# A change to a kernel

A Trainium2 kernel in raw Bass. Each change is traced through the code before it is run; then its result is given, and at the end why.

## The kernel

This version passes the check below. Parts that the changes do not touch are left out, as marked.

~~~python
from contextlib import ExitStack, contextmanager
import concourse.bass as bass
import concourse.mybir as mybir
import numpy as np
from concourse.alu_op_type import AluOpType as OP
ACT = mybir.ActivationFunctionType
AX = mybir.AxisListType
F32 = mybir.dt.float32
BF16 = mybir.dt.bfloat16
I32 = mybir.dt.int32
B, S, D, S2 = 2, 512, 256, 1024
NT = B * S
P = 128
DC = D // P
FF = 1024
FC = FF // P
H = 16
E_, L_, R_ = 6, 100, 16
LN_EPS = 1e-5
BIG = 1e30
FMIN = float(np.finfo(np.float32).min)
ROUND = 12582912.0
FX = 4096.0
FXMAX = 8 * FX - 1
HALF = 0.49998
# ... lines 26 to 42 left out
NVEC = _n
MHA = {
# ... lines 45 to 49 left out
class Tok:
    def __init__(self, ch, n):
        self.ch, self.n = ch, n
class Chan:
    def __init__(self, nc, ctx, name, step=1):
        self.sem, self.step, self.n, self.name = ctx.enter_context(nc.semaphore(name)), step, 0, name
class Prog:
    def __init__(self, nc, ctx, aps):
        self.nc, self.ctx, self.a = nc, ctx, aps
        self.pe, self.dve, self.act, self.pool, self.sp = nc.tensor, nc.vector, nc.scalar, nc.gpsimd, nc.sync
        self.c = {n: Chan(nc, ctx, "s_" + n) for n in ("pe", "dve", "act", "pool")}
        self.inner = {n: Chan(nc, ctx, "l_" + n) for n in ("pe", "dve", "act", "pool")}
        self.d_st = Chan(nc, ctx, "l_dma", 16)
        self.d_st2 = Chan(nc, ctx, "l_dma_2", 16)
        self.waited = {}
    def mark(self, eng, ins):
        ch = self.c[eng]
        ins.then_inc(ch.sem, 1)
        ch.n += 1
        return Tok(ch, ch.n)
    def E(self, ins):
        return self.mark("pe", ins)
    def V(self, ins):
        return self.mark("dve", ins)
    def A(self, ins):
        return self.mark("act", ins)
    def G(self, ins):
        return self.mark("pool", ins)
    def dma_chan(self, name):
        return Chan(self.nc, self.ctx, "d_" + name, 16)
    def dma(self, ch, out, in_, eng=None):
        (eng or self.sp).dma_start(out, in_).then_inc(ch.sem, 16)
        ch.n += 16
        return Tok(ch, ch.n)
    def W(self, eng, *toks):
        todo = list(toks)
        last = {}
        while todo:
            t = todo.pop()
            if isinstance(t, (list, tuple)):
                todo += t
            elif t is not None and t.n > last.get(t.ch.name, (0,))[0]:
                last[t.ch.name] = t.n, t.ch
        for name, (n, ch) in last.items():
            if n > self.waited.get((id(eng), name), 0):
                self.waited[id(eng), name] = n
                eng.wait_ge(ch.sem, n)
    def now(self, *names):
        return [Tok(self.c[n], self.c[n].n) for n in names if self.c[n].n]
    def meet(self, *dma):
        toks = self.now("pe", "dve", "act", "pool")
        for eng in (self.pe, self.dve, self.act, self.pool, self.sp):
            self.W(eng, toks, *dma)
    @contextmanager
    def fori(self, trips):
        self.meet()
        outer, outer_waited, self.c = self.c, self.waited, self.inner
        with self.nc.Fori(0, trips) as i:
            self.waited = {}
            every = list(self.inner.values()) + [self.d_st, self.d_st2]
            for ch in every:
                ch.n = 0
            yield i
            self.meet()
            self.nc.all_engine_barrier(sems_to_clear=range(every[0].sem.num, every[-1].sem.num + 1))
        self.c, self.waited = outer, outer_waited
        self.ring = [None] * 4
def view(t, off, *dims):
    n = int(np.prod(dims))
    ap = t[:, off:off + n]
    if len(dims) == 1:
        return ap
    names = "abcd"[:len(dims)]
    pat = "p (" + " ".join(names) + ") -> p " + " ".join(names)
    return ap.rearrange(pat, **{k: v for k, v in zip(names[1:], dims[1:])})
def decoder(nc, a, stages):
    ctx = ExitStack()
    with ctx:
        def sb(name, cols, dt=F32):
            return ctx.enter_context(nc.sbuf_tensor(name, [P, cols], dt))
        g = Prog(nc, ctx, a)
        g.X = view(sb("resid", DC * NT), 0, DC, NT)
        g.Hn = view(sb("normed", DC * NT), 0, DC, NT)
        g.ctxK = view(sb("ctx_keys", 16 * D), 0, 16, D)
        g.ctxT = view(sb("ctx_feat", DC * B * S2), 0, DC, B * S2)
        g.WA = sb("arena_a", 8192)
        g.WB = sb("arena_b", 8192)
        g.work = sb("work", 19 * 1024)
        g.wst = sb("head_weights", 3 * DC * P + P + 8)
        g.wst2 = sb("head_weights_2", 3 * DC * P)
        g.extra = sb("extra", 2048)
        g.vec = sb("vecs", NVEC)
        g.one = sb("mean_matrix", P)
        g.ones = sb("ones_matrix", P)
        g.iden = sb("identity", P)
        g.small = sb("small", 256)
        g.ps = ctx.enter_context(nc.psum_tensor("ps", [P, 4096], F32))
        g.ring = [None] * 4
        g.ring_i = 0
        g.d_in = g.dma_chan("in")
        g.d_ctx = g.dma_chan("ctx")
        g.d_w = g.dma_chan("w")
        g.d_w2 = g.dma_chan("w2")
        g.d_out = g.dma_chan("out")
        g.d_scr = g.dma_chan("scratch")
        g.dma(g.d_in, g.vec[:, :], a["vecs"])
        g.dma(g.d_in, g.iden[:, :], a["ident"])
        t_in = g.dma(g.d_in, g.X, a["xT"].rearrange("(c p) t -> p c t", p=P))
        g.dma(g.d_ctx, g.ctxK, a["ctx_keys"].rearrange("(k p) d -> p k d", p=P), nc.scalar)
        g.t_ctx = g.dma(g.d_ctx, g.ctxT, a["ctxT"].rearrange("(c p) t -> p c t", p=P), nc.scalar)
        g.V(nc.vector.memset(g.one[:, :], 1.0 / D))
        g.V(nc.vector.memset(g.ones[:, :], 1.0))
        const = sb("constants", 3)
        g.eps, g.ln15, g.e9 = (const[:, j:j + 1] for j in range(3))
        for ap, value in ((g.eps, LN_EPS), (g.ln15, 15 * float(np.log(2.0))), (g.e9, 1e-9)):
            g.V(nc.vector.memset(ap, value))
        g.meet(t_in, g.t_ctx)
        g.resid = [t_in, t_in]
# ... lines 168 to 173 left out
def vcol(g, name, c=0):
    return g.vec[:, VCOL[name] + c:VCOL[name] + c + 1]
def slot(g):
    i = g.ring_i
    g.ring_i = (i + 1) % 4
    g.W(g.pe, g.ring[i])
    return i, g.ps[:, i * 1024:(i + 1) * 1024]
def half(n):
    return slice(n * S, (n + 1) * S)
def layernorm(g, src, dst, ready, sq, tmp, w=None, b=None, put=None):
    one = g.one[:, :]
    im, mean = slot(g)
    iv, var = slot(g)
    t1 = []
    for n in range(B):
        g.W(g.pe, ready[n])
        for c in range(DC):
            mm = g.pe.matmul(mean[:, half(n)], one, src[:, c, half(n)], start=c == 0, stop=c == DC - 1)
        t1.append(g.E(mm))
    t2 = []
    for n in range(B):
        g.W(g.dve, t1[n], ready[n])
        for c in range(DC):
            t = g.V(g.dve.tensor_tensor(dst[:, c, half(n)], src[:, c, half(n)], mean[:, half(n)], OP.subtract))
        t2.append(t)
    g.ring[im] = t2[-1]
    t3 = []
    for n in range(B):
        g.W(g.act, t2[n])
        t3.append(g.A(g.act.activation(sq[:, :, half(n)], dst[:, :, half(n)], ACT.Square)))
    t4 = []
    for n in range(B):
        g.W(g.pe, t3[n])
        for c in range(DC):
            mm = g.pe.matmul(var[:, half(n)], one, sq[:, c, half(n)], start=c == 0, stop=c == DC - 1)
        t4.append(g.E(mm))
    t6 = []
    for n in range(B):
        g.W(g.act, t4[n])
        t5 = g.A(g.act.activation(tmp[:, half(n)], var[:, half(n)], ACT.Ln, bias=g.eps))
        g.W(g.act, t5)
        t6.append(g.A(g.act.activation(tmp[:, half(n)], tmp[:, half(n)], ACT.Exp, scale=-0.5)))
    g.ring[iv] = t6[-1]
    out = []
    for n in range(B):
        g.W(g.dve, t6[n])
        for c in range(DC):
            last = w is None
            o = put(c, n) if last and put is not None else dst[:, c, half(n)]
            t = g.V(g.dve.tensor_tensor(o, dst[:, c, half(n)], tmp[:, half(n)], OP.mult))
            if not last:
                g.W(g.dve, t)
                o = put(c, n) if put is not None else dst[:, c, half(n)]
                t = g.V(g.dve.tensor_scalar(o, dst[:, c, half(n)], vcol(g, w, c), vcol(g, b, c), OP.mult, OP.add))
        out.append(t)
    return tuple(out)
def project(g, wT, src, kts, mts, evac, ready, src_ap=None):
    out = []
    for m in range(mts):
        i, ps = slot(g)
        for n in range(B):
            g.W(g.pe, ready[n] if isinstance(ready, tuple) else ready)
            for k in range(kts):
                rhs = src_ap(k, n) if src_ap else src[:, k, half(n)]
                mm = g.pe.matmul(ps[:, half(n)], wT[:, k, m * P:(m + 1) * P], rhs, start=k == 0, stop=k == kts - 1)
        t = g.E(mm)
        g.ring[i] = evac(m, ps, t)
        out.append(g.ring[i])
    return out
def add_resid(g, bias=None, scale=None):
    toks = []
    def evac(m, ps, t):
        g.W(g.dve, t)
        if bias is None:
            t = g.V(g.dve.tensor_tensor(g.X[:, m, :], ps, g.X[:, m, :], OP.add))
        else:
            t = g.V(g.dve.scalar_tensor_tensor(out=g.X[:, m, :], in0=ps, scalar=vcol(g, bias, m),
                                               in1=g.X[:, m, :], op0=OP.add, op1=OP.add))
        g.resid = [t, t]
        return t
    return evac
def load(g, ch, dst, src, *after):
    g.W(g.sp, *after)
    return g.dma(ch, dst, src)
def l0_attn(g):
    a = g.a
    A, Bt, w = g.WA, g.WB, g.work
    tw = load(g, g.d_w, A[:, :], a["w_l0_attn"])
    W = {n: view(A, i * 512, 2, 256) for i, n in enumerate(("qk", "v", "g", "o"))}
# ... lines 263 to 267 left out
    K = 1024
# ... lines 269 to 276 left out
    t1 = layernorm(g, g.X, hin, g.resid, sq, tmp)
# ... lines 278 to 306 left out
    def ev_qk(m, ps, t):
        g.W(g.act, t)
        g.A(g.act.activation(kk[:, m, :], ps, ACT.Copy))
        return g.A(g.act.activation(sq[:, m, :], ps, ACT.Square))
    tq = project(g, W["qk"], xcf, DC, DC, ev_qk, tx[-1])
    def ev_v(m, ps, t):
        g.W(g.act, t)
        return g.A(g.act.activation(v[:, m, :], ps, ACT.Copy))
    tv = project(g, W["v"], xcf, DC, DC, ev_v, tx[-1])
    for m in range(DC):
        i, ps = slot(g)
# ... lines 318 to 323 left out
        g.ring[i] = t
# ... lines 325 to 331 left out
    def ev_g(m, ps, t):
        g.W(g.act, t)
        return g.A(g.act.activation(gate[:, m, :], ps, ACT.Sigmoid, bias=vcol(g, "L0_attn_g_b", m)))
# ... lines 335 to 357 left out
    def ev_o(m, ps, t):
        g.W(g.act, t)
        return g.A(g.act.activation(ao[:, m, :], ps, ACT.Copy))
    to = project(g, W["o"], gate, DC, DC, ev_o, t)
    tn = layernorm(g, ao, g.Hn, [to[-1]] * 2, sq, tmp, "L0_attn_onorm_w", "L0_attn_onorm_b")
# ... lines 363 to 368 left out
    tn = layernorm(g, x2, h2, [t, t], sq, tmp, "L0_attn_ln2_w", "L0_attn_ln2_b")
# ... lines 370 to 374 left out
        def ev_gate(_, ps, t):
            g.W(g.act, t, ts[m % 2])
            g.tsil = g.A(g.act.activation(sil[m % 2], ps, ACT.Silu))
            return g.tsil
        def ev_up(_, ps, t):
            g.W(g.dve, t, g.tsil)
            ts[m % 2] = g.V(g.dve.tensor_tensor(hid[:, m, :], ps, sil[m % 2], OP.mult))
            return ts[m % 2]
        project(g, Wg[:, :, m * P:(m + 1) * P], h2, DC, 1, ev_gate, tn)
        th = project(g, Wu[:, :, m * P:(m + 1) * P], h2, DC, 1, ev_up, tn)[0]
    def ev_d(m, ps, t):
        g.W(g.dve, t)
        t = g.V(g.dve.scalar_tensor_tensor(out=x2[:, m, :], in0=ps, scalar=vcol(g, "L0_attn_gamma2", m),
                                           in1=x2[:, m, :], op0=OP.mult, op1=OP.add))
        g.W(g.dve, t)
        t2 = g.V(g.dve.tensor_tensor(g.X[:, m, :], g.X[:, m, :], x2[:, m, :], OP.add))
        g.resid = [t2, t2]
        return t
    project(g, Wd, hid, FC, DC, ev_d, th)
def l0_xattn(g):
    w, K = g.work, 1024
    sq, tmp = view(w, 0, 2, NT), view(w, 2 * K, NT)
    hid = [view(w, (3 + 4 * b) * K, 8, S) for b in range(B)]
    t1 = layernorm(g, g.X, g.Hn, g.resid, sq, tmp)
# ... lines 399 to 412 left out
        i, ps = slot(g)
# ... lines 414 to 422 left out
        g.ring[i] = t
        g.resid[b] = t
def l0_ffn(g):
    a, w, K = g.a, g.work, 1024
# ... lines 427 to 430 left out
    WT, WD = view(Bt, 3500, 2, D), view(Bt, 4100, 2, D)
# ... lines 432 to 434 left out
    tw = load(g, g.d_w, AT[0:R_, :], a["l0f_AT"])
# ... lines 436 to 440 left out
    tw = load(g, g.d_w, wtb, a["l0f_wtb"].partition_broadcast(P))
    sq, tmp = view(w, 0, 2, NT), view(w, 2 * K, NT)
    t1 = layernorm(g, g.X, g.Hn, g.resid, sq, tmp)
    g.W(g.pe, tw)
    for c in range(DC):
        i, ps = slot(g)
# ... lines 447 to 457 left out
        i, ps = slot(g)
# ... lines 459 to 465 left out
    PT = view(w, 3 * K, E_, NT)
    prob = [view(w, 9 * K + 1024 * j, n) for j in range(2)]
# ... lines 468 to 473 left out
        i, ps = slot(g)
# ... lines 475 to 489 left out
        tn = g.V(g.dve.tensor_scalar(ng, mx[:, 0:6], -1.0 / 16, None, OP.mult))
# ... lines 491 to 502 left out
        g.ring[i] = te
# ... lines 504 to 523 left out
        i, ps = slot(g)
# ... lines 525 to 551 left out
        g.resid = [u, u]
        return te
    project(g, WD, zb, DC, DC, ev, tuple(tz))
def l1_attn(g):
    a, w, K = g.a, g.work, 1024
    A, Bt = g.WA, g.WB
    tw = load(g, g.d_w, Bt[:, 0:2048], a["w_l1_attn"])
    W = {n: view(Bt, i * 512, 2, 256) for i, n in enumerate(("k", "v", "r", "o"))}
# ... lines 560 to 562 left out
    t1 = layernorm(g, g.X, g.Hn, g.resid, sq, tmp, put=lambda c, n: hp[:, c, n, 1:])
# ... lines 564 to 579 left out
    g.W(g.pe, tw)
    def copy_to(dst, func=ACT.Copy):
        def ev(m, ps, t):
            g.W(g.act, t)
            return g.A(g.act.activation(dst[:, m, :], ps, func))
        return ev
# ... lines 586 to 593 left out
    t0 = g.V(g.dve.memset(pb[:, :, :, 0:1], -BIG))
    t0 = g.V(g.dve.memset(qb[:, :, :, 0:1], 0.0))
# ... lines 596 to 604 left out
    sp, sn = view(A, 4200, 2, B, S), view(g.WB, 4200 - 100, 2, B, S)
# ... lines 606 to 608 left out
    def clamp_exp(dst, t):
        g.W(g.dve, t)
        t = g.V(g.dve.tensor_scalar(dst, dst, -30.0, None, OP.max))
        g.W(g.act, t)
        return g.A(g.act.activation(dst, dst, ACT.Exp))
# ... lines 614 to 650 left out
def l1_xattn(g):
    a, w, K = g.a, g.work, 1024
    A, Bt = g.WA, g.WB
    tw = load(g, g.d_w, Bt[:, 0:1024], a["w_l1_xattn"])
    W = [view(Bt, 0, 2, D), view(Bt, 512, 2, D)]
# ... lines 656 to 663 left out
    prob = [view(w, (7 + j) * K, S2) for j in range(4)]
    PT = [view(w, 11 * K, 8, S), view(w, 15 * K, 8, S)]
# ... lines 666 to 668 left out
    pfree, ptfree, n_u = [None] * 4, [None] * 2, 0
    for hop in range(2):
        def ev(m, ps, t):
            g.W(g.act, t)
            return g.A(g.act.activation(key[:, m, :], ps, ACT.Copy))
# ... lines 674 to 717 left out
    g.resid = [t, t]
def quantize(g, src, dst, tmp, sc, ready, engine=None):
    am, s, inv, al = (sc[:, i:i + 1] for i in range(4))
    g.W(g.dve, ready)
# ... lines 722 to 733 left out
    a, w, K = g.a, g.work, 1024
    A, Bt = g.WA, g.WB
    tw = load(g, g.d_w, A[:, 0:4096], a["w_l1_ffn"])
# ... lines 737 to 744 left out
    t1 = layernorm(g, g.X, g.Hn, g.resid, sq, tmp)
# ... lines 746 to 755 left out
    def ev1(m, ps, t):
        g.W(g.act, t, tb1)
        return g.A(g.act.activation(hid[:, m, :], ps, ACT.Gelu, scale=ss[:, 0:1], bias=b1s[:, m:m + 1]))
# ... lines 759 to 769 left out
    def ev2(m, ps, t):
        g.W(g.dve, t)
        t = g.V(g.dve.tensor_scalar(o[:, m, :], ps, ss[:, 1:2], b2s[:, m:m + 1], OP.mult, OP.add))
        g.W(g.dve, t)
        t2 = g.V(g.dve.tensor_tensor(g.X[:, m, :], g.X[:, m, :], o[:, m, :], OP.add))
        g.resid = [t2, t2]
        return t
    project(g, W2q.rearrange("p (c f) -> p c f", c=FC), hidq.rearrange("p (c t) -> p c t", c=FC), FC, DC, ev2,
            [tq, tw2])
def mha(g, name):
    a, w, K = g.a, g.work, 1024
    cf = MHA[name]
    kind, nh, rows, keys = cf["kind"], cf["heads"], cf["rows"], cf["keys"]
    cross = name.endswith("xattn")
    nk = keys // P
    src = g.ctxT if cross else g.Hn
    kstride = S2 if cross else S
    q = [view(w, h * K, NT) for h in range(nh)]
    kT = view(w, 4 * K, B, keys)
    v = view(w, 6 * K, B, nk, P)
    NP = 3
    prob = [view(w, (8 + j) * K, keys) for j in range(NP)]
    PT = [view(w, (11 + 4 * j) * K, nh, nk, P) for j in range(2)]
    ws = [view(g.wst, 256 * i, 2, P) for i in range(3)]
    bv = g.wst[:, 768:768 + P]
    bqk = g.wst[:, 768 + P:768 + P + 2]
    sm = view(g.small, 0, 64)
    fixed = kind == "fixed"
    A, Bt = g.WA, g.WB
    fx = [view(A, o, K) for o in (0, K, 2 * K, 3 * K, 6 * K, 7 * K)] if fixed else None
    oT = view(A, 0, 8, NT) if not fixed and kind != "grouped" else None
    if fixed:
        oT = view(Bt, 0, 8, NT)
        sgn = [view(A, 4096 + j * 512, 512) for j in range(2)]
        nint = [view(A, 5120 + j * 512, 512).bitcast(I32) for j in range(2)]
    if kind == "grouped":
        G = view(A, 0, B, 4, S2)
        NEG = view(Bt, 0, B, 4, S2)
# ... lines 808 to 815 left out
        oT = None
# ... lines 817 to 829 left out
        oT = None
# ... lines 831 to 840 left out
        oT = g.ctxK.rearrange("p k d -> p (k d)").rearrange("p (g t) -> p g t", t=NT)
    with g.fori(cf["groups"]) as gi:
        g.ring = [None] * 4
        g.ring_i = 0
        tw = g.dma(g.d_st, g.wst[:, 0:768], wsrc[gi])
        tw = g.dma(g.d_st, bqk, a["bqk_" + name][gi])
        tw = g.dma(g.d_st, bv, a["bv_" + name][gi].partition_broadcast(P))
# ... lines 848 to 870 left out
        i, ps = slot(g)
# ... lines 872 to 921 left out
        units = [(b, qt, h) for b in range(B) for qt in range(4) for h in range(nh)]
# ... lines 923 to 925 left out
        n_t = 0
        def nkeys(qt):
            return (qt + 1) * P if cf["causal"] else keys
        def front(u):
# ... lines 930 to 1022 left out
        n_u = len(units)
# ... lines 1024 to 1030 left out
    return oT
def out_project(g, name, oT, wo_at, bias, ready):
    n = MHA[name]["groups"]
    wo = view(wo_at, 0, n, D)
    tw = load(g, g.d_w, wo, g.a["wo_" + name])
    g.W(g.pe, tw)
    project(g, wo, oT, n, DC, add_resid(g, bias), ready)
def norm_for(g):
    w, K = g.work, 1024
    return layernorm(g, g.X, g.Hn, g.resid, view(w, 0, 2, NT), view(w, 2 * K, NT))
def fixed_in_place(g, x, tmp, n_cols, t, pre):
    g.W(g.dve, t)
    t = g.V(g.dve.tensor_scalar(x, x, pre, FXMAX, OP.mult, OP.min))
    g.W(g.dve, t)
    t = g.V(g.dve.tensor_scalar(x, x, -FXMAX, None, OP.max))
    g.W(g.act, t)
    t = g.A(g.act.activation(tmp, x, ACT.Sign))
    g.W(g.dve, t)
    ti = tmp.bitcast(I32)
    t = g.V(g.dve.scalar_tensor_tensor(out=ti, in0=tmp, scalar=-HALF, in1=x, op0=OP.mult, op1=OP.add))
    g.W(g.dve, t)
    return g.V(g.dve.tensor_scalar(x, ti, 1.0 / FX, None, OP.mult))
class Stages:
    pass
ATTEND_AGE = dict(scores=0, max=1, exp=2, mult=3, turn=4, pv=5, put=6)
def attend(g, c, old, new, hook=None):
    T, n_u = {}, c.units
    done = lambda name, i: T.get((name, i))
    def due(stage):
        i = step - ATTEND_AGE[stage]
        return i, (new if i >= 0 else old) and i < n_u
    n_turn = [0]
    for step in range(n_u if new else ATTEND_AGE["put"]):
        if hook:
            hook(step, T, done)
        i, on = due("exp")
        if on:
            p = c.prob[i % c.NP][:, 0:c.keys(i)]
            g.W(g.act, done("max", i))
            T["exp", i] = g.A(g.act.activation(p, p, ACT.Exp, scale=-1.0, bias=c.minmax[:, i % 8:i % 8 + 1],
                                               accum_out=c.sums[:, i % 8:i % 8 + 1]))
        i, on = due("put")
        if on:
            g.W(g.act, done("pv", i), done("mult", i))
            T["put", i] = g.A(g.act.activation(c.out(i), c.o_psum[i % 2][:, 0:c.dh], ACT.Copy,
                                               scale=c.recip[:, i % 8:i % 8 + 1]))
        i, on = due("mult")
        if on:
            g.W(g.dve, done("exp", i), done("put", i - 8))
            T["mult", i] = g.V(g.dve.reciprocal(c.recip[:, i % 8:i % 8 + 1], c.sums[:, i % 8:i % 8 + 1]))
            if c.mult is not None:
                p = c.prob[i % c.NP][:, 0:c.keys(i)]
                T["mult", i] = g.V(g.dve.tensor_tensor(p, p, c.mult(i), OP.mult))
        i, on = due("max")
        if on:
            n = c.keys(i)
            g.W(g.dve, done("scores", i), done("turn", i - c.NP), done("exp", i - 8))
            T["max", i] = g.V(g.dve.tensor_tensor_reduce(c.prob[i % c.NP][:, 0:n], c.s_psum[i % c.NS][:, 0:n], c.add(i),
                                                         -1.0, BIG * 3e8, OP.add, OP.min,
                                                         c.minmax[:, i % 8:i % 8 + 1]))
        i, on = due("scores")
        if on:
            g.W(g.pe, done("max", i - c.NS))
            T["scores", i] = g.E(c.scores(i, c.s_psum[i % c.NS], T))
        i, on = due("turn")
        if on:
            n = c.keys(i)
            g.W(g.pe, done("mult", i) or done("exp", i))
            for o in range(0, n, S):
                z = n_turn[0] % 2
                n_turn[0] += 1
                nt = (min(n, o + S) - o) // P
                g.W(g.pe, T.get(("turn_free", z)))
                for kt in range(nt):
                    mm = g.pe.transpose(c.t_psum[z][:, kt * P:(kt + 1) * P],
                                        c.prob[i % c.NP][:, o + kt * P:o + (kt + 1) * P], g.iden[:, :])
                t = T["turn", i] = g.E(mm)
                dst = c.PT[i % 2][:, o // P:o // P + nt, :].rearrange("p k t -> p (k t)")
                g.W(g.act, t, done("pv", i - 2))
                T["turn_free", z] = T["turned", i] = g.A(g.act.activation(dst, c.t_psum[z][:, 0:nt * P], ACT.Copy))
        i, on = due("pv")
        if on:
            nt = c.keys(i) // P
            g.W(g.pe, done("turned", i), done("put", i - 2))
            if c.before_v:
                c.before_v(i, T)
            for kt in range(nt):
                mm = g.pe.matmul(c.o_psum[i % 2][:, 0:c.dh], c.PT[i % 2][:, kt, :], c.v(i, kt),
                                 start=kt == 0, stop=kt == nt - 1)
            T["pv", i] = g.E(mm)
    return T
def thin_heads(g, name):
    a, w, K = g.a, g.work, 1024
    grouped = name == "L2_xattn"
    keys, causal = (S2, False) if grouped else (S, True)
    nk, NK, dh = keys // P, B * keys, D // H
    src = g.ctxT if grouped else g.Hn
    ROWS = 6 * dh
    scr_q = g.nc.dram_tensor("parts_q_" + name, (3, D + dh, NT), BF16, kind="Internal").ap()
    scr_k = g.nc.dram_tensor("parts_k_" + name, (3, D + dh, NK), BF16, kind="Internal").ap()
    W = [view(g.extra, 512 * j, 2, D) for j in range(4)]
    bv, bqk = g.wst[:, 0:D], g.wst[:, D:D + 4]
    load(g, g.d_w, g.extra[:, 0:2048], a["w_" + name])
    load(g, g.d_w, bqk, a["bqk_" + name])
    tw = load(g, g.d_w, bv, a["bv_" + name].partition_broadcast(P))
    if grouped:
        G, NEG = view(g.WA, 0, B, 4, S2), view(g.WB, 0, B, 4, S2)
# ... lines 1138 to 1142 left out
        bias = [view(g.WB, (1 + z) * S, S) for z in range(2)]
# ... lines 1144 to 1154 left out
    QP = view(w, 7 * K, 3, DC, NT // 2).bitcast(BF16)
    KP = view(w, 10 * K, 3, DC, NK // 2).bitcast(BF16)
    g.ring = [None] * 4
    rest = [view(w, 4 * K + j * S, S) for j in range(6)]
    rest_free = [None] * 3
    n_c = 0
    t_parts = {}
    for part, wj, x, n_tok, dst in (("q", 0, g.Hn, NT, QP), ("k", 1, src, NK, KP)):
# ... lines 1163 to 1194 left out
        for j in range(3):
            g.dma(g.d_scr, scr[j, 0:D].rearrange("(c p) t -> p c t", p=P), dst[:, j])
            t_scr = g.dma(g.d_scr, scr[j, D:D + dh], dst[0:dh, j, 0])
    if grouped:
        g.W(g.dve, tG)
# ... lines 1200 to 1203 left out
        g.W(g.dve, t)
    for k0 in range(0, B * nk, 4):
        i, ps = slot(g)
        for j in range(4):
            for c in range(DC):
                mm = g.pe.matmul(ps[:, j * D:(j + 1) * D], src[:, c, (k0 + j) * P:(k0 + j + 1) * P], W[2][:, c, :],
                                 start=c == 0, stop=c == 1)
        g.W(g.dve, g.E(mm))
        tv = g.ring[i] = g.V(g.dve.tensor_tensor(v[:, k0:k0 + 4, :], ps.rearrange("p (k d) -> p k d", k=4),
                                                 bv.unsqueeze(1).broadcast_to([P, 4, D]), OP.add))
    g.meet(t_scr, tG)
    qs = [view(w, 4 * K + z * S, S).bitcast(BF16) for z in range(2)]
    ks = [view(w, (5 + z) * K, K).bitcast(BF16) for z in range(2)]
    vh = [view(g.wst2, 256 * z, B * nk, dh) for z in range(2)]
    O = view(w, 7 * K, 8, D)
    c = Stages()
    c.units, c.NP, c.NS, c.dh = 2 * B * 4, 4, 2, dh
    c.prob = [view(w, (9 + j) * K, keys) for j in range(4)]
    c.PT = [view(w, (13 + j) * K, nk, P) for j in range(2)]
    c.s_psum = [g.ps[:, z * 1024:(z + 1) * 1024] for z in range(2)]
    c.t_psum = [g.ps[:, (4 + z) * S:(5 + z) * S] for z in range(2)]
    c.o_psum = [g.ps[:, (6 + z) * S:(7 + z) * S] for z in range(2)]
    c.minmax, c.sums, c.recip = (g.small[:, 8 * j:8 * j + 8] for j in range(3))
    where = lambda i: (i % 16 // 8, i % 8 // 4, i % 4)
    c.keys = lambda i: (i % 4 + 1) * P if causal else keys
    def fetch(ch, z, head):
        f0 = head * dh
        for blk, jq, jk in ((0, 0, 0), (1, 1, 0), (2, 2, 0), (3, 0, 1), (4, 1, 1), (5, 0, 2)):
            r = slice(blk * dh, (blk + 1) * dh)
            g.dma(ch, qs[z][r, 0:NT], scr_q[jq, bass.ds(f0, dh), :])
            t = g.dma(ch, ks[z][r, 0:NK], scr_k[jk, bass.ds(f0, dh), :])
        if not grouped:
            t = g.dma(ch, slope[z], a["slopes"][bass.ds(head, 1)].partition_broadcast(P))
        return t
    def iteration(pair, old, new, ch0=None, ch1=None):
        if grouped:
            c.add = lambda i: NEG[:, where(i)[1], where(i)[2], :]
            c.mult = lambda i: G[:, where(i)[1], where(i)[2], :]
        else:
            c.add = lambda i: bias[where(i)[0]][:, S - c.keys(i):S]
            c.mult = None
        def scores(i, ps, T):
            h, b, qt = where(i)
            n = c.keys(i)
            q0 = b * S + qt * P
            if i == 8:
                g.W(g.pe, T["set1"])
            for o in range(0, n, S):
                e_ = min(n, o + S)
                mm = g.pe.matmul(ps[:, o:e_], qs[h][0:ROWS, q0:q0 + P], ks[h][0:ROWS, b * keys + o:b * keys + e_],
                                 start=True, stop=True)
            return mm
        c.scores = scores
        c.v = lambda i, kt: vh[where(i)[0]][:, where(i)[1] * nk + kt, :]
        def before_v(i, T):
            if i in (0, 8):
                g.W(g.pe, T["vh", where(i)[0]])
        c.before_v = before_v
        def out(i):
            h, b, qt = where(i)
            head = (2 * pair if i >= 0 else 2 * pair - 2) + h
            return O[:, b * 4 + qt, bass.ds(head * dh, dh)]
        c.out = out
        def hook(step, T, done):
            if not new:
                return
            if step == 0:
                T["set1"] = fetch(ch1, 1, 2 * pair + 1)
            if step == 2 and not grouped:
                g.W(g.pool, T["set1"], done("max", -1))
                T["bias1"] = g.G(g.pool.tensor_scalar(bias[1], rel, slope[1], 1.0, OP.mult, OP.mult))
            if step == 9 and not grouped:
                g.W(g.dve, T["bias1"])
            if step in (0, 6):
                z = int(step == 6)
                g.W(g.act, done("pv", -1))
                T["vh", z] = g.A(g.act.activation(vh[z], v[:, :, bass.ds((2 * pair + z) * dh, dh)], ACT.Copy))
            if step == 9:
                g.W(g.sp, done("scores", 7), T.get("bias1"), first_bias if not old else None)
                T["set0"] = fetch(ch0, 0, 2 * pair + 2)
            if step == 12 and not grouped:
                g.W(g.pool, T["set0"], done("max", 7))
                T["bias0"] = g.G(g.pool.tensor_scalar(bias[0], rel, slope[0], 1.0, OP.mult, OP.mult))
        T = attend(g, c, old, new, hook)
        if new:
            g.W(g.pe, T["set0"])
    g.W(g.sp, t_scr)
    t0 = fetch(g.d_w, 0, 0)
    g.W(g.pe, t0)
    first_bias = None
    if not grouped:
        g.W(g.pool, t0)
        first_bias = g.G(g.pool.tensor_scalar(bias[0], rel, slope[0], 1.0, OP.mult, OP.mult))
        g.W(g.dve, first_bias)
    iteration(0, False, True, g.d_w, g.d_w2)
    with g.fori(H // 2 - 1) as i:
        iteration(i + 1, True, True, g.d_st, g.d_st2)
    iteration(H // 2, True, False)
    g.meet()
    oT = view(w, 9 * K, DC, NT)
    for m in range(DC):
        i, ps = slot(g)
        for qt in range(8):
            mm = g.pe.transpose(ps[:, qt * P:(qt + 1) * P], O[:, qt, m * P:(m + 1) * P], g.iden[:, :])
        g.W(g.act, g.E(mm))
        t = g.ring[i] = g.A(g.act.activation(oT[:, m, :], ps, ACT.Copy))
    project(g, W[3], oT, DC, DC, add_resid(g, name + ("_wo_b" if grouped else "_b_proj")), t)
def norm_for_at(g, off):
    w, K = g.work, 1024
    return layernorm(g, g.X, g.Hn, g.resid, view(w, off, 2, NT), view(w, off + 2 * K, NT))
def fixed_attention(g, oT):
    a, w, K, A = g.a, g.work, 1024, g.WA
    nh, rows, nk, G = 2, 64, S // P, MHA["L2_attn"]["groups"]
    q = [[view(w, (4 * s + h) * K, NT) for h in range(nh)] for s in range(2)]
    kT = [view(w, (4 * s + 2) * K, NT) for s in range(2)]
    v = [view(w, (4 * s + 3) * K, B, nk, P) for s in range(2)]
    NE, NA, NS = 16, 8, 4
    ex = [view(w, 8 * K + j * S, S) for j in range(NE)]
    total = [view(w, 16 * K + j * S, S) for j in range(2)]
    diag = [view(w, 17 * K + j * S, S) for j in range(2)]
    sign = [view(w, 18 * K + j * S, S) for j in range(2)]
    attn = [view(A, j * S, S) for j in range(NA)]
    score = [view(A, (8 + j) * S, S).bitcast(I32) for j in range(NS)]
    whole = [view(A, (12 + j) * S, S).bitcast(I32) for j in range(2)]
    oy, osign = view(A, 14 * S, S), view(A, 15 * S, S)
    py, psign = ([view(g.extra, (2 * x + j) * S, S) for j in range(2)] for x in range(2))
    weights = [g.wst[:, 0:768], g.wst2[:, 0:768]]
    step_col, minus_half = g.small[:, 0:1], g.small[:, 1:2]
    recip = [g.small[:, 8 + 8 * j:12 + 8 * j] for j in range(2)]
    bank = [g.ps[:, i * S:(i + 1) * S] for i in range(8)]
    s_bank, r_bank, o_bank, p_bank = bank[0:3], bank[3:5], bank[5], bank[6:8]
    tiles = [(s, b, h, kt) for s in range(2) for b in range(B) for h in range(nh) for kt in range(nk)]
    n_t, per = len(tiles), B * nh * nk
    AGE = dict(scores=0, trunc=1, clip=2, exp=3, add=4, sum=5, diag=6, R=7, norm=11, int=12, conv=13, pv=15,
               out=17, osign=18, oint=19, oput=20)
    def chunk(s, what, n, z, ready):
        W = [view(weights[s], 256 * i, 2, P) for i in range(3)]
        ps = p_bank[z]
        g.W(g.pe, chunk.psum_free[z])
        if what == "v":
            for j in range(4):
                for c in range(DC):
                    k0 = n * S + j * P
                    mm = g.pe.matmul(ps[:, j * P:(j + 1) * P], g.Hn[:, c, k0:k0 + P], W[2][:, c, :],
                                     start=c == 0, stop=c == 1)
        else:
            for c in range(DC):
                mm = g.pe.matmul(ps, W[what == "k"][:, c, :], g.Hn[:, c, half(n)], start=c == 0, stop=c == 1)
        t = g.E(mm)
        yield
        g.W(g.act, t, chunk.free[z])
        g.A(g.act.activation(py[z], ps, ACT.Copy, scale=FX))
# ... lines 1356 to 1370 left out
        chunk.free[z] = t
        yield t
    QK, V_ = [("q", 0), ("k", 0), ("q", 1), ("k", 1)], [("v", 0), ("v", 1)]
    def chunks(s, which, ready):
        running, toks = [], []
# ... lines 1376 to 1387 left out
        g.projected = toks
    def chunks_step(r, toks):
        t = next(r)
        if isinstance(t, Tok):
            toks.append(t)
        return t
    def body(first, old, new, fetch_even=None, fetch_odd=None):
        chunk.psum_free, chunk.free = [None] * 2, [None] * 2
        T, running = {}, {}
        done = lambda name, i: T.get((name, i))
        plan = {0: ("v0", 0, V_, None),
                4: ("qk1", 1, QK, None),
                16: ("v1", 1, V_, lambda: done("pv", -1)),
                20: ("qk0", 0, QK, lambda: done("qk", per - 1))} if new else {}
        def due(stage):
            i = step - AGE[stage]
            return i, (new if i >= 0 else old) and i < n_t
        def head_due(stage):
            i, on = due(stage)
            return i // nk, on and i % nk == nk - 1
        for step in range(n_t if new else AGE["oput"] + 1):
# ... lines 1409 to 1454 left out
                T["add", i] = g.G(g.pool.tensor_tensor(total[u % 2], in0, ex[i % NE], OP.add))
# ... lines 1456 to 1524 left out
    wsrc = a["w_L2_attn"]
    def fetch(ch, s, group):
        def go(after=None):
            g.W(g.sp, after)
            return g.dma(ch, weights[s], wsrc[group])
        return go
# ... lines 1531 to 1538 left out
    chunk.psum_free, chunk.free = [None] * 2, [None] * 2
    for _ in chunks(0, QK, lambda: None):
# ... lines 1541 to 1545 left out
    wo = view(w, 0, G, D)
    tw = load(g, g.d_w, wo, a["wo_L2_attn"])
# ... lines 1548 to 1552 left out
    oT = view(g.WB, 0, 8, NT)
    wo, tw = fixed_attention(g, oT)
# ... lines 1555 to 1557 left out
    g.ring = [None] * 4
    def ev(m, ps, t):
        g.W(g.act, t)
        t = t0 = g.A(g.act.activation(y[:, m, :], ps, ACT.Identity, bias=vcol(g, "L2_attn_b_proj", m)))
        t = fixed_in_place(g, y[:, m, :], z[:, m, :], NT, t, FX)
        g.W(g.dve, t)
        t = g.V(g.dve.tensor_tensor(g.X[:, m, :], g.X[:, m, :], y[:, m, :], OP.add))
        g.resid = [t, t]
        return t0
    project(g, wo, oT, 8, DC, ev, None)
def l2_xattn(g):
    thin_heads(g, "L2_xattn")
def l2_ffn(g):
    a, w, K = g.a, g.work, 1024
    M = 64
    Bt = g.WB
    win, w1, w2, wo = view(Bt, 0, 2, M), view(Bt, 128, FF), view(Bt, 1200, FC, M), view(Bt, 1800, D)
# ... lines 1575 to 1577 left out
    tw = load(g, g.d_w, wo[0:M], a["l2f_wout"])
    t1 = norm_for(g)
# ... lines 1580 to 1583 left out
    def thin(wT, rhs, kts, dst, bias, ready):
        i, ps = slot(g)
        for n in range(B):
            g.W(g.pe, ready)
            for k in range(kts):
                mm = g.pe.matmul(ps[0:M, half(n)], wT[:, k, :], rhs[:, k, half(n)], start=k == 0, stop=k == kts - 1)
        t = g.E(mm)
        g.W(g.act, t)
        t = g.ring[i] = g.A(g.act.activation(dst[0:M], ps[0:M], ACT.Identity, bias=vcol(g, bias)[0:M]))
        return t
    t = thin(win, g.Hn, DC, s, "L2_ffn_bin_", t1)
    for m in range(FC):
        i, ps = slot(g)
        g.W(g.pe, t)
        for n in range(B):
            mm = g.pe.matmul(ps[:, half(n)], w1[0:M, m * P:(m + 1) * P], s[0:M, half(n)], start=True, stop=True)
        tp = g.E(mm)
        g.W(g.act, tp)
        th = g.ring[i] = g.A(g.act.activation(hid[:, m, :], ps, ACT.Relu, bias=vcol(g, "L2_ffn_b1", m)))
    t = thin(w2, hid, FC, g2, "L2_ffn_b2", th)
    ev = add_resid(g, "L2_ffn_bout")
    for m in range(DC):
        i, ps = slot(g)
        g.W(g.pe, t)
        for n in range(B):
            mm = g.pe.matmul(ps[:, half(n)], wo[0:M, m * P:(m + 1) * P], g2[0:M, half(n)], start=True, stop=True)
        g.ring[i] = ev(m, ps, g.E(mm))
def l3_attn(g):
    thin_heads(g, "L3_attn")
def l3_xattn(g):
    norm_for(g)
    oT = mha(g, "L3_xattn")
    out_project(g, "L3_xattn", oT, g.WB, "L3_xattn_bo", None)
def ternary(g, src, dst, tmp, sc, ready):
    n = P * 2048
    am, s, inv, al = (sc[:, i:i + 1] for i in range(4))
    g.W(g.dve, ready)
    t = g.V(g.dve.tensor_reduce(am, src, AX.X, OP.add, apply_absolute_value=True))
    g.W(g.pool, t)
    t = g.G(g.pool.partition_all_reduce(al, am, P, bass.bass_isa.ReduceOp.add))
    g.W(g.dve, t)
    t = g.V(g.dve.tensor_scalar(s, al, 1.0 / n, 1e-8, OP.mult, OP.max))
    g.W(g.dve, t)
    t = g.V(g.dve.reciprocal(inv, s))
    g.W(g.dve, t)
    t = g.V(g.dve.tensor_scalar(tmp, src, inv, ROUND, OP.mult, OP.add))
    g.W(g.dve, t)
    t = g.V(g.dve.tensor_scalar(tmp, tmp, ROUND, 1.0, OP.subtract, OP.min))
    g.W(g.dve, t)
    return g.V(g.dve.tensor_scalar(dst, tmp, -1.0, None, OP.max))
def l3_ffn(g):
    a, w, K = g.a, g.work, 1024
    A = g.WA
    tw = load(g, g.d_w, A[:, 0:4096], a["w_l3_ffn"])
    W1, W2 = A[:, 0:2048], A[:, 2048:4096]
    sc = [view(g.small, 4 * i, 4) for i in range(2)]
    tw1 = ternary(g, W1, W1, A[:, 4096:6144], sc[0], tw)
    tw2 = ternary(g, W2, W2, A[:, 6144:8192], sc[1], tw)
    t1 = norm_for(g)
    hid = view(w, 4 * K, FC, NT)
    def ev1(m, ps, t):
        g.W(g.act, t)
        return g.A(g.act.activation(hid[:, m, :], ps, ACT.Gelu, bias=vcol(g, "L3_ffn_b1", m)))
# ... lines 1647 to 1650 left out
STAGES = [l0_attn, l0_xattn, l0_ffn, l1_attn, l1_xattn, l1_ffn, l2_attn, l2_xattn, l2_ffn, l3_attn, l3_xattn, l3_ffn]
def kxm(w):
    k, m = w.shape
    return np.ascontiguousarray(w.reshape(k // P, P, m).transpose(1, 0, 2))
def head_pack(w, rows, dh):
    k = w.shape[0]
    out = np.zeros((k, H, rows), w.dtype)
    out[:, :, :dh] = w.reshape(k, H, dh)
    return out.reshape(k, H * rows)
def lay_out(i):
# ... lines 1661 to 1672 left out
    V = np.zeros((P, NVEC), f)
# ... lines 1674 to 1682 left out
    def packs(*ws):
        return np.concatenate([kxm(np.ascontiguousarray(w)).reshape(P, -1) for w in ws], axis=1)
# ... lines 1685 to 1695 left out
    o["rank"] = np.tile(np.arange(E_, 0, -1, dtype=f), (P, 1))
# ... lines 1697 to 1704 left out
    M = 64
    o["l2f_win"] = kxm(i["L2_ffn_Win"])
    w1, w2 = np.zeros((M, M, 16), f), np.zeros((M, 16, M), f)
    for m in range(M):
        w1[m, m], w2[m, :, m] = i["L2_ffn_W1"][m], i["L2_ffn_W2"][m]
    o["l2f_w1"] = w1.reshape(M, FF)
    o["l2f_w2"] = kxm(w2.reshape(FF, M))
    o["l2f_wout"] = np.ascontiguousarray(i["L2_ffn_Wout"])
    wqkv = i["L2_attn_w_qkv"].reshape(3, 1024, D)
    wa, ba = i["L3_attn_W_attn"].reshape(D, 3, D), i["L3_attn_b_attn"].reshape(3, D)
    heads = {
        "L2_attn": ([wqkv[j].T for j in range(3)], [z1024] * 3, i["L2_attn_w_proj"].T),
        "L2_xattn": ([i[f"L2_xattn_w{n}_k"] for n in "qkv"], [i[f"L2_xattn_w{n}_b"] for n in "qkv"], i["L2_xattn_wo_k"]),
        "L3_attn": ([wa[:, j] for j in range(3)], [ba[j] for j in range(3)], i["L3_attn_W_proj"]),
        "L3_xattn": ([i["L3_xattn_W" + n].T for n in "qkv"], [i["L3_xattn_b" + n] for n in "qkv"], i["L3_xattn_Wo"].T),
    }
    for n, (ws, bs, wo) in heads.items():
        if MHA[n]["dh"] == 16:
            o["w_" + n] = packs(*ws, wo)
            o["bqk_" + n] = np.concatenate([x.reshape(2, P).T for x in bs[:2]], axis=1)
            o["bv_" + n] = np.ascontiguousarray(bs[2])
            continue
        G, rows, dh = MHA[n]["groups"], MHA[n]["rows"], MHA[n]["dh"]
        wp = [kxm(head_pack(w, rows, dh)).reshape(P, DC, G, P) for w in ws]
        ahead = 2 if n == "L2_attn" else 0
        o["w_" + n] = np.zeros((G + ahead, P, 3 * DC * P), f)
        o["w_" + n][:G] = np.stack(wp).transpose(3, 1, 0, 2, 4).reshape(G, P, 3 * DC * P)
        bp = [head_pack(b[None], rows, dh).reshape(G, P) for b in bs]
        o["bqk_" + n] = np.ascontiguousarray(np.stack(bp[:2], axis=2))
        o["bv_" + n] = np.ascontiguousarray(bp[2])
        o["wo_" + n] = kxm(np.ascontiguousarray(head_pack(np.ascontiguousarray(wo.T), rows, dh).T))
    j = np.arange(S)[None, :] - (S - P) - np.arange(P)[:, None]
    o["rel"] = np.where(j <= 0, j, -1e30).astype(f)
    o["causal"] = np.where(j <= 0, 0, -1e30).astype(f)
    start = 2.0 ** (-2.0 ** (-(np.log2(H) - 3)))
    o["slopes"] = np.array([start * start ** h for h in range(H + 1)], f)
    return o
def kernel(**inputs):
    import concourse.bacc as bacc
    from concourse.bass_utils import run_bass_kernel_spmd
    arrays = lay_out({k: np.asarray(v) for k, v in inputs.items()})
    nc = bacc.Bacc("TRN2", target_bir_lowering=False, num_devices=1)
    a = {n: nc.dram_tensor("in_" + n, x.shape, mybir.dt.from_np(x.dtype), kind="ExternalInput").ap()
         for n, x in arrays.items()}
    a["out"] = nc.dram_tensor("out_x", (D, NT), F32, kind="ExternalOutput").ap()
    decoder(nc, a, range(len(STAGES)))
    r = run_bass_kernel_spmd(nc, [{"in_" + k: v for k, v in arrays.items()}], core_ids=[0])
    return np.ascontiguousarray(r.results[0]["out_x"].T).reshape(B, S, D)
~~~

## The check

Each version is built for the chip and then run in the instruction-level simulator with its race detector on. The run must end, and the outputs must be finite and agree with the reference within bounds. A version can fail by a data race, a semaphore race, a deadlock, NaN or inf, wrong values, a read of memory that it has not written, or a refusal by the build. The simulator fills memory that was never written with NaN and refuses most reads of bytes that still belong to an earlier tile. The race detector takes semaphore waits and drains, with what follows from them, as order. Queue order serves between TensorE's matmuls and transposes, except in the row-tile case below; on another engine it does not order a compute instruction's write after an earlier compute instruction's read, whatever the distance. It also counts as data races, when nothing orders them, two engines on one PSUM bank and 32-partition quadrant, reads included; two matmuls from different row tiles of one tiling mode into one bank and quadrant; and two Pool instructions in which different Q7 cores both read or both write the same 16 partitions, the cores being counted from each operand's start partition. A wait on an engine's compute instruction covers its earlier compute instructions. Most reads of SBUF or PSUM bytes last written under another tensor's name are refused, padding included.

## Change 1, to the kernel above

~~~diff
--- before.py
+++ after.py
@@ -136,7 +136,7 @@
         g.WB = sb("arena_b", 8192)
         g.work = sb("work", 19 * 1024)
         g.wst = sb("head_weights", 3 * DC * P + P + 8)
-        g.wst2 = sb("head_weights_2", 3 * DC * P)
+        g.wst2 = sb("head_weights_2", 3 * DC * P + P + 8)
         g.extra = sb("extra", 2048)
         g.vec = sb("vecs", NVEC)
         g.one = sb("mean_matrix", P)
@@ -1052,7 +1052,7 @@
     return g.V(g.dve.tensor_scalar(x, ti, 1.0 / FX, None, OP.mult))
 class Stages:
     pass
-ATTEND_AGE = dict(scores=0, max=1, exp=2, mult=3, turn=4, pv=5, put=6)
+ATTEND_AGE = dict(scores=0, max=1, exp=2, mult=3, turn=4, pv=5, put=6, finish=7)
 def attend(g, c, old, new, hook=None):
     T, n_u = {}, c.units
     done = lambda name, i: T.get((name, i))
@@ -1060,7 +1060,7 @@
         i = step - ATTEND_AGE[stage]
         return i, (new if i >= 0 else old) and i < n_u
     n_turn = [0]
-    for step in range(n_u if new else ATTEND_AGE["put"]):
+    for step in range(n_u if new else ATTEND_AGE["finish"]):
         if hook:
             hook(step, T, done)
         i, on = due("exp")
@@ -1108,6 +1108,16 @@
                 dst = c.PT[i % 2][:, o // P:o // P + nt, :].rearrange("p k t -> p (k t)")
                 g.W(g.act, t, done("pv", i - 2))
                 T["turn_free", z] = T["turned", i] = g.A(g.act.activation(dst, c.t_psum[z][:, 0:nt * P], ACT.Copy))
+        i, on = due("finish")
+        if on and c.finish and c.finish(i):
+            tile, dst = c.finish(i)
+            z = n_turn[0] % 2
+            n_turn[0] += 1
+            g.W(g.pe, done("put", i), T.get(("turn_free", z)))
+            for qt in range(4):
+                mm = g.pe.transpose(c.t_psum[z][:, qt * P:(qt + 1) * P], tile[:, qt, :], g.iden[:, :])
+            g.W(g.act, g.E(mm))
+            T["turn_free", z] = g.A(g.act.activation(dst, c.t_psum[z], ACT.Copy))
         i, on = due("pv")
         if on:
             nt = c.keys(i) // P
@@ -1217,10 +1227,10 @@
     vh = [view(g.wst2, 256 * z, B * nk, dh) for z in range(2)]
     O = view(w, 7 * K, 8, D)
     c = Stages()
-    c.units, c.NP, c.NS, c.dh = 2 * B * 4, 4, 2, dh
-    c.prob = [view(w, (9 + j) * K, keys) for j in range(4)]
-    c.PT = [view(w, (13 + j) * K, nk, P) for j in range(2)]
-    c.s_psum = [g.ps[:, z * 1024:(z + 1) * 1024] for z in range(2)]
+    c.units, c.NP, c.NS, c.dh, c.finish = 2 * B * 4, 8, 2048 // keys, dh, None
+    c.prob = [view(w, (9 + j) * K, keys) for j in range(8)]
+    c.PT = [view(w, (17 + j) * K, nk, P) for j in range(2)]
+    c.s_psum = [g.ps[:, z * keys:(z + 1) * keys] for z in range(c.NS)]
     c.t_psum = [g.ps[:, (4 + z) * S:(5 + z) * S] for z in range(2)]
     c.o_psum = [g.ps[:, (6 + z) * S:(7 + z) * S] for z in range(2)]
     c.minmax, c.sums, c.recip = (g.small[:, 8 * j:8 * j + 8] for j in range(3))
@@ -1308,6 +1318,135 @@
         g.W(g.act, g.E(mm))
         t = g.ring[i] = g.A(g.act.activation(oT[:, m, :], ps, ACT.Copy))
     project(g, W[3], oT, DC, DC, add_resid(g, name + ("_wo_b" if grouped else "_b_proj")), t)
+def wide_heads(g, name):
+    a, w, K = g.a, g.work, 1024
+    nh, rows, nk, G = 2, 64, S // P, MHA[name]["groups"]
+    q = [[view(w, (4 * s + h) * K, NT) for h in range(nh)] for s in range(2)]
+    kT = [view(w, (4 * s + 2) * K, NT) for s in range(2)]
+    v = [view(w, (4 * s + 3) * K, B, nk, P) for s in range(2)]
+    O = [[view(w, 8 * K + (2 * s + b) * S, 4, P) for b in range(B)] for s in range(2)]
+    weights = [g.wst[:, 0:898], g.wst2[:, 0:898]]
+    causal, wo, oT = view(g.WB, 0, S), view(g.WB, S, G, D), view(g.WA, 0, G, NT)
+    c = Stages()
+    c.units, c.NP, c.NS, c.dh, c.before_v, c.mult = 2 * B * nh * 4, 8, 2, 64, None, None
+    c.prob = [view(w, 10 * K + j * S, S) for j in range(8)]
+    c.PT = [view(w, 14 * K + j * S, nk, P) for j in range(2)]
+    bank = [g.ps[:, z * S:(z + 1) * S] for z in range(8)]
+    c.s_psum, c.t_psum, c.o_psum, p_bank = bank[0:2], bank[2:4], bank[4:6], bank[6:8]
+    c.minmax, c.sums, c.recip = (g.small[:, 8 * j:8 * j + 8] for j in range(3))
+    units = [(s, b, h, qt) for s in range(2) for b in range(B) for h in range(nh) for qt in range(4)]
+    per = c.units // 2
+    c.keys = lambda i: (i % 4 + 1) * P
+    c.add = lambda i: causal[:, S - c.keys(i):S]
+    def fetch(ch, s, group, *after):
+        g.W(g.sp, *after)
+        return g.dma(ch, weights[s], a["w_" + name][group])
+    def project_group(s, T):
+        W = [view(weights[s], 256 * j, 2, P) for j in range(3)]
+        bv, bqk = weights[s][:, 768:896], weights[s][:, 896:898]
+        free, out = [None] * 2, []
+        for n_c, (what, n) in enumerate([("q", 0), ("k", 0), ("q", 1), ("k", 1), ("v", 0), ("v", 1)]):
+            ps = p_bank[n_c % 2]
+            g.W(g.pe, free[n_c % 2])
+            if what == "v":
+                for j in range(4):
+                    for x in range(DC):
+                        k0 = n * S2 + j * P
+                        mm = g.pe.matmul(ps[:, j * P:(j + 1) * P], g.ctxT[:, x, k0:k0 + P], W[2][:, x, :],
+                                         start=x == 0, stop=x == 1)
+            else:
+                src, t0 = (g.Hn, n * S) if what == "q" else (g.ctxT, n * S2)
+                for x in range(DC):
+                    mm = g.pe.matmul(ps, W[what == "k"][:, x, :], src[:, x, t0:t0 + S], start=x == 0, stop=x == 1)
+            t = g.E(mm)
+            yield
+            if what == "q":
+                g.W(g.dve, t)
+                for h in range(nh):
+                    r = slice(h * rows, (h + 1) * rows)
+                    t = g.V(g.dve.tensor_scalar(q[s][h][r, half(n)], ps[r], bqk[r, 0:1], 0.125, OP.add, OP.mult))
+            elif what == "k":
+                g.W(g.act, t)
+                t = g.A(g.act.activation(kT[s][:, half(n)], ps, ACT.Identity, bias=bqk[:, 1:2]))
+            else:
+                g.W(g.dve, t)
+                t = g.V(g.dve.tensor_tensor(v[s][:, n], ps.rearrange("p (k d) -> p k d", k=4),
+                                            bv.unsqueeze(1).broadcast_to([P, 4, P]), OP.add))
+            free[n_c % 2] = t
+            out.append(t)
+            yield
+        T["projected", s] = out
+    def iteration(first, old, new, ch0=None, ch1=None):
+        running = []
+        def scores(i, ps, T):
+            s, b, h, qt = units[i]
+            n, q0 = c.keys(i), b * S + qt * P
+            if i == per:
+                g.W(g.pe, T["projected", 1])
+            return g.pe.matmul(ps[:, 0:n], q[s][h][:, q0:q0 + P], kT[s][:, b * S:b * S + n], start=True, stop=True)
+        c.scores = scores
+        c.v = lambda i, kt: v[units[i % c.units][0]][:, units[i % c.units][1], kt,
+                                                     units[i % c.units][2] * rows:(units[i % c.units][2] + 1) * rows]
+        def out(i):
+            s, b, h, qt = units[i % c.units]
+            return O[s][b][:, qt, h * rows:(h + 1) * rows]
+        c.out = out
+        def finish(i):
+            s, b, h, qt = units[i % c.units]
+            if (h, qt) != (1, 3):
+                return None
+            return O[s][b], oT[:, (first if i >= 0 else first - 2) + s, half(b)]
+        c.finish = finish
+        def hook(step, T, done):
+            if not new:
+                return
+            if step == 0:
+                T["w0"] = fetch(ch0, 0, first + 2)
+                running.append(project_group(1, T))
+            if step == per:
+                T["w1"] = fetch(ch1, 1, first + 3, g.now("pe", "dve", "act"))
+                g.W(g.pe, T["w0"])
+                g.W(g.dve, T["w0"])
+                g.W(g.act, T["w0"])
+                running.append(project_group(0, T))
+            if step == 2 or step == per + 6:
+                g.W(g.dve, done("pv", -1 if step == 2 else per - 1), done("scores", per - 1))
+            for r in list(running):
+                if step in (per + 1, per + 2, per + 3):
+                    g.W(g.dve, done("scores", per - 1))
+                    g.W(g.act, done("scores", per - 1))
+                if next(r, "end") == "end":
+                    running.remove(r)
+            if step == 6:
+                g.W(g.dve, done("pv", -1))
+            if step == per + 6:
+                g.W(g.dve, done("pv", per - 1))
+        T = attend(g, c, old, new, hook)
+        if new:
+            for e in (g.pe, g.dve, g.act):
+                g.W(e, T["w1"])
+        for r in running:
+            for _ in r:
+                pass
+    tc = load(g, g.d_w2, causal, a["causal"])
+    tw = load(g, g.d_w2, wo, a["wo_" + name])
+    t0, t1 = fetch(g.d_w, 0, 0), fetch(g.d_scr, 1, 1)
+    tn = layernorm(g, g.X, g.Hn, g.resid, view(w, 12 * K, 2, NT), view(w, 14 * K, NT))
+    for s in range(2):
+        for h in range(nh):
+            z = g.G(g.pool.memset(q[s][h], 0.0))
+    g.meet(tn, tw, t0, t1)
+    first_group = {}
+    for _ in project_group(0, first_group):
+        pass
+    g.W(g.pe, first_group["projected", 0])
+    iteration(0, False, True, g.d_w, g.d_w2)
+    with g.fori(G // 2 - 1) as i:
+        iteration(2 * i + 2, True, True, g.d_st, g.d_st2)
+    iteration(G, True, False)
+    g.ring = [None] * 4
+    g.W(g.pe, g.now("act", "dve"))
+    project(g, wo, oT, G, DC, add_resid(g, name + "_bo"), None)
 def norm_for_at(g, off):
     w, K = g.work, 1024
     return layernorm(g, g.X, g.Hn, g.resid, view(w, off, 2, NT), view(w, off + 2 * K, NT))
@@ -1327,7 +1466,7 @@
     whole = [view(A, (12 + j) * S, S).bitcast(I32) for j in range(2)]
     oy, osign = view(A, 14 * S, S), view(A, 15 * S, S)
     py, psign = ([view(g.extra, (2 * x + j) * S, S) for j in range(2)] for x in range(2))
-    weights = [g.wst[:, 0:768], g.wst2[:, 0:768]]
+    weights = [g.wst[:, 0:898], g.wst2[:, 0:898]]
     step_col, minus_half = g.small[:, 0:1], g.small[:, 1:2]
     recip = [g.small[:, 8 + 8 * j:12 + 8 * j] for j in range(2)]
     bank = [g.ps[:, i * S:(i + 1) * S] for i in range(8)]
@@ -1611,9 +1750,7 @@
 def l3_attn(g):
     thin_heads(g, "L3_attn")
 def l3_xattn(g):
-    norm_for(g)
-    oT = mha(g, "L3_xattn")
-    out_project(g, "L3_xattn", oT, g.WB, "L3_xattn_bo", None)
+    wide_heads(g, "L3_xattn")
 def ternary(g, src, dst, tmp, sc, ready):
     n = P * 2048
     am, s, inv, al = (sc[:, i:i + 1] for i in range(4))
@@ -1726,12 +1863,11 @@
             continue
         G, rows, dh = MHA[n]["groups"], MHA[n]["rows"], MHA[n]["dh"]
         wp = [kxm(head_pack(w, rows, dh)).reshape(P, DC, G, P) for w in ws]
-        ahead = 2 if n == "L2_attn" else 0
-        o["w_" + n] = np.zeros((G + ahead, P, 3 * DC * P), f)
-        o["w_" + n][:G] = np.stack(wp).transpose(3, 1, 0, 2, 4).reshape(G, P, 3 * DC * P)
+        o["w_" + n] = np.zeros((G + 2, P, 3 * DC * P + P + 2), f)
+        o["w_" + n][:G, :, :768] = np.stack(wp).transpose(3, 1, 0, 2, 4).reshape(G, P, 3 * DC * P)
         bp = [head_pack(b[None], rows, dh).reshape(G, P) for b in bs]
-        o["bqk_" + n] = np.ascontiguousarray(np.stack(bp[:2], axis=2))
-        o["bv_" + n] = np.ascontiguousarray(bp[2])
+        o["w_" + n][:G, :, 768:896] = bp[2][:, None, :]
+        o["w_" + n][:G, :, 896:898] = np.stack(bp[:2], axis=2)
         o["wo_" + n] = kxm(np.ascontiguousarray(head_pack(np.ascontiguousarray(wo.T), rows, dh).T))
     j = np.arange(S)[None, :] - (S - P) - np.arange(P)[:, None]
     o["rel"] = np.where(j <= 0, j, -1e30).astype(f)
~~~

### Trace

1. Hunks in order.
 - `g.wst2` grows from 768 to 904 columns.
 - `ATTEND_AGE` gains `finish=7`, and the drain range goes from 6 to 7 steps.
 - `attend` gains a finish stage: PE transposes into `t_psum[z]`, then an ACT copy into `dst`.
 - `thin_heads`: `NP` goes 4 to 8, `NS` becomes `2048 // keys`, `PT` moves to 17K, `s_psum` is sized by `keys`.
 - New `wide_heads`: uses `work` 0 to 15K, `WA` (oT), `WB` (causal, wo), `wst`, `wst2`, `small`, all eight PSUM banks, channels d_w, d_w2, d_scr, d_st, d_st2.
 - `fixed_attention`: weight tiles become 898 columns.
 - `l3_xattn` calls `wide_heads`; `norm_for`, `mha` and `out_project` go from it.
 - `lay_out`: `w_` arrays become (G+2, P, 898) with biases inside; `bqk_` and `bv_` vanish for the wide stages.

2. Space. Printed columns: 2048+2048+4096+4096+8192+8192+19456+904+904+2048+128·3+256+3 = 52627, or 210508 bytes. The Trainium skill gives about 208 KiB usable, which leaves about 2,300 bytes, about 580 columns, for `vecs`. `NVEC` is left out, so the total cannot be closed; growth is only 544 bytes. No finding.

3. `lay_out` and the L2 weights. `np.stack(wp).transpose(3, 1, 0, 2, 4)` is (G, P, 3, DC, P), 768 columns per row. `bp[2][:, None, :]` broadcasts into 768:896, and the stacked (G, P, 2) into 896:898. `weights[s]` in `fixed_attention` is 898 wide on both tiles, equal to `wsrc[group]`. Is `a["bqk_" + name]` still needed? Printed readers are `mha`, now uncalled in the printed stages, and `thin_heads`, whose arrays are written in the `dh == 16` branch. Closed.

4. `thin_heads`. Grouped: `prob` spans 9K to 17K, `PT` 17K to 19K, exactly the end of `work` (19·1024). O holds 7K to 9K. Earlier users such as KP (10K to 16K) are cut off by `g.meet(t_scr, tG)`. NS is 2 for 1024 keys and 4 for 512; both fill columns 0 to 2047, banks 0 to 3, while `t_psum` has banks 4 and 5. With 16 units, i % 8 and i % 4 stay consistent for negative i. `done("turn", i - 8)` is None for i below 8 in an old iteration, but the meet at each loop edge orders that reuse. The seventh drain step issues nothing: unit 0 has `new` False. `c.finish` is None there. Closed.

5. The finish stage. In `wide_heads`, units 7, 15, 23, 31 finish. Unit 7's finish comes at step 14; unit 31's at step 6 of the next iteration as i = -1, group `first - 2 + 1`. Does the transpose race with the puts? `g.W(g.pe, done("put", i), ...)` waits on an ACT instruction, which covers the earlier puts of that tile. A later put into O follows the ACT copy that waited on the transposes. `oT` is 8·1024 columns if G is 8, all of `WA`. Index range: `first` runs 0, 2, 4, 6, then 8 for the drain, so groups 0 to 7 are written. The range holds.

6. Entry of `wide_heads`. `causal` and `wo` are loaded into `WB` without an after-token. Earlier readers of `WB` in `thin_heads` (rel, bias) precede its last `g.meet()`, which includes SP; afterwards only `O`, `oT`, `extra` and `X` are printed as used. `wst` and `wst2` readers there also precede that meet. Pool memsets touch 0 to 2K and 4K to 6K, disjoint from O (7K to 9K) and oT (9K to 11K). The layernorm scratch is 12K to 15K. No race here.

7. Weight buffer 0, first iteration. Who reads `wst`? After `g.meet(tn, tw, t0, t1)` comes `for _ in project_group(0, first_group)`. PE reads `W = [view(weights[s], 256 * j, 2, P) ...]` with s = 0, for q, k, q, k, v, v: matmul operands in `wst` 0:768. DVE reads `bqk[r, 0:1]` and `bv`, ACT reads `bqk[:, 1:2]`, all in `wst` 768:898.
 Then `g.W(g.pe, first_group["projected", 0])`: PE alone waits. Next `iteration(0, False, True, g.d_w, g.d_w2)` enters `attend`, whose first act at step 0 is `hook`, which runs `T["w0"] = fetch(ch0, 0, first + 2)`.
 That is `g.W(g.sp, *after)` with `after` empty, then `g.dma(ch, weights[0], a["w_" + name][2])`, a write of columns 0:898 of `wst` issued from SP.

8. Does anything else order that write after the reads? SP's last wait is the meet before `project_group`, so it knows nothing of those matmuls, tensor_scalars or activations. The waits in `project_group` are on PE, DVE and ACT. No fori sits between: the first `self.meet()` of the fori comes after iteration 0. A wait on PE holds PE, not SP. By the Trainium skill the engines run in parallel and synchronise only through semaphores, and a DMA's wait happens on the issuing sequencer before dispatch; here there is none. So the DMA write of `wst` is unordered against the PE, DVE and ACT reads of `wst`. This is a write-after-read data race, on every schedule.

9. The loop iterations. In fori trip 0, `first` = 2, the step-0 fetch into buffer 0 follows the entry meet, and the group-0 projection of the former iteration (steps 16 to 28) precedes it. Trip 2 is alike through the closing meet and barrier. The step-16 fetch of buffer 1 takes `g.now("pe", "dve", "act")`, and the group-1 generator ends by step 12, so that one is ordered. Only iteration 0's first fetch lacks the order. Last group index: 6 + 3 = 9, inside G + 2 = 10.

10. Other overlaps. Group-1 projection writes `v[1]` at step 9, while pv of unit -1 is issued at step 4 and waited on by DVE at step 6. Group 0 writes `q[0]` at step 17 after a wait on `scores` 15, and `v[0]` from step 25 after a wait on pv 15 at step 22. Banks 6 and 7 are guarded by `free`. The causal view: `S - n + x - (S - P) - p = x - qt·P - p`, which is the right mask; ctx keys at `n * S2 + j * P` cover the first 512, enough for a causal mask. No value fault seen; `MHA` and the older q scale are left out.

11. Weighing. The space sum cannot be closed but grew little. Each other access is ordered by a quoted wait. The one certain fault is in step 8: the prefetch of group 2 into `wst` at step 0 of `iteration(0, ...)` against group 0's projection. The forecast is that the race detector reports a data race on `head_weights` between the SP DMA write and the projection's reads.

Verdict before the run: it fails with a data race (chance of passing: 4 in 100).

### Result

The version failed with a data race.

~~~text
RaceCondition: Single-core race (core 0)
READ(head_weights) without proper synchronization with prior op WRITE(head_weights) that updates d_w to 1216, but this READ only waited on d_w >= 1200. The prior op is SDMA packets on HWDGE queue of SP (qSPDynamicHW) engines 0,1,2,3,4,5,6,7,8,9,10,11,12,13,14,15 (#494 on engine 0).
Prior Instruction I-7536 :  SP DMACopy wait:S[s_pe]>=412 out=[dt.float32@head_weights_set:[[904, 128], [1, 898]]] in=[dt.float32@in_w_L3_xattn_set+229888:[[898, 128], [1, 898]]] queue=qSPDynamicHW mode=Copy oob_is_err=True cce_op=AluOpType.bypass single_packet=False ant_dge_precooked=True  update:S[d_w]+=16
Current Instruction I-7493 :  PE Matmult wait:S[s_pe]>=412 out=[dt.float32@ps_set+3072:[[4096, 128], [1, 512]]] in=[dt.float32@normed_set:[[2048, 128], [1, 512]], dt.float32@head_weights_set:[[904, 128], [1, 128]]] start_tensor_calc=True stop_tensor_calc=False tile_size=(128, 128) tile_position=(0, 0) 
~~~

## Trying a fix

Steps 7 and 8 found it: I-7536, the copy that takes `d_w` to 1216, refills `head_weights` while I-7493, group 0's query matmul into `ps` 3072, knows only 1200. SP must wait for the projection. `l3_ffn` likewise reloads `WA`, now holding `oT`, with no printed wait.

~~~diff
--- before.py
+++ after.py
@@ -1440,5 +1440,6 @@
     for _ in project_group(0, first_group):
         pass
-    g.W(g.pe, first_group["projected", 0])
+    for e in (g.pe, g.sp):
+        g.W(e, first_group["projected", 0])
     iteration(0, False, True, g.d_w, g.d_w2)
     with g.fori(G // 2 - 1) as i:
@@ -1772,5 +1773,5 @@
     a, w, K = g.a, g.work, 1024
     A = g.WA
-    tw = load(g, g.d_w, A[:, 0:4096], a["w_l3_ffn"])
+    tw = load(g, g.d_w, A[:, 0:4096], a["w_l3_ffn"], g.now("pe"))
     W1, W2 = A[:, 0:2048], A[:, 2048:4096]
     sc = [view(g.small, 4 * i, 4) for i in range(2)]
~~~

The `projected` tokens are the evacuations on DVE and ACT, each of which waited for its matmuls, so SP's wait covers all three readers of `wst` before the refill. The wait in `l3_ffn` covers the last matmuls on `oT`; a left-out meet may make it redundant. Neither adds space, an increment or a cycle. The risk is a fault later in `wide_heads`, or wrong values, that this race hid. Chance of passing: 86 in 100.

The patched version passed the check.

The run confirms that SP's wait on `projected` closes the race; nothing was run on a chip. The patch cures the fault and in `wide_heads` gives up only the overlap of the first refill with group 0's projection. The hunk in `l3_ffn` was not tested alone and guesses at left-out lines: if they already make SP wait for PE there, it adds nothing, and otherwise it closes a second race, on `WA`.

## Why change 1 failed

The deciding rule is in the check and the code: a DMA write must be ordered against the reads of the bytes it replaces, and here, where the readers are compute engines, that order comes only from waits or drains that the issuing queue makes, or inherits. Before the change `l3_xattn` called `mha`, which loads `wst` inside `g.fori`, after the entry meet and each trip's closing meet.

A chip's result could be harmed: the Trainium skill says engines run in parallel and synchronise only through semaphores, so group 0 could be projected with group 2's weights (not run).

The trace in hindsight. Step 8, on step 7's listing, decided it. One side remark in step 4 is false: "`done("turn", i - 8)` is None for i below 8 in an old iteration". The drained units -4 to -1 get their turn at steps 0 to 3, so the entry exists for i = 4 to 7, whose max runs at steps 5 to 8. Only i = -1 to 3 find None, and the meet orders their reuse; for 4 to 7 the wait itself orders it, not the meet.

Step 10's "Banks 6 and 7 are guarded by `free`" holds only inside one projection, since `free` starts as `[None] * 2` in each; between projections the order comes from PE's wait on `first_group["projected", 0]`, from the scores' waits on later DVE `max` instructions, and from the meets. The finding is untouched. Step 6's "only `O`, `oT`, `extra` and `X` are printed as used" also leaves out `g.iden`, the `vecs` bias and PSUM; the two loads into `WB` write none of them.

The trace checked the entry of `wide_heads` but not its exit. Its last projection reads `oT` in `WA`, and `l3_ffn` reloads columns 0 to 4095 of it. Whether left-out lines order the two cannot be told from the page, so step 11's "Each other access is ordered by a quoted wait" claims too much.

The space doubt of step 2 rested on the left-out `NVEC`; the version built and ran, so it fits. Steps 5 and 9 take G as 8 with `MHA` left out.

To carry over. When a weight prefetch is moved to the head of a pipelined iteration, check the peeled first iteration: where the prologue's readers of that buffer are compute engines, the issuing queue must be ordered after them, by a wait or drain that it makes or inherits. Here the loop's entry meet comes only later.
